# A change to a kernel

A Trainium2 kernel in raw Bass. Each change is traced through the code before it is run; then its result is given, and at the end why.

## The inputs

From the reference program:

~~~python
kernel_name = 'mk_gnn_ffn_d2_gnn_r8_8d4dd6'
~~~

The reference program's inputs, by name, type and shape:

~~~text
x: float32 [6250, 256]
src: int32 [206250]
dst: int32 [206250]
edge_attr_3: float32 [206250, 3]
L0_gnn_W: float32 [256, 256]
L0_gnn_a_src: float32 [8, 32]
L0_gnn_a_dst: float32 [8, 32]
L0_gnn_edge_W: float32 [256, 3]
L0_gnn_edge_b: float32 [256]
L0_gnn_bias: float32 [256]
L0_ffn_Wr: float32 [256, 8]
L0_ffn_br: float32 [8]
L0_ffn_ln_g: float32 [8, 256]
L0_ffn_ln_b: float32 [8, 256]
L0_ffn_W1: float32 [8, 256, 1024]
L0_ffn_b1: float32 [8, 1024]
L0_ffn_W2: float32 [8, 1024, 256]
L0_ffn_b2: float32 [8, 256]
L1_gnn_W: float32 [256, 256]
L1_gnn_attn_l: float32 [1, 8, 32]
L1_gnn_attn_r: float32 [1, 8, 32]
L1_gnn_bias: float32 [256]
L1_ffn_gate_w: float32 [256, 8]
L1_ffn_gate_b: float32 [8]
L1_ffn_w1: float32 [8, 256, 1024]
L1_ffn_b1: float32 [8, 1024]
L1_ffn_w2: float32 [8, 1024, 256]
L1_ffn_b2: float32 [8, 256]
~~~

## The kernel

This version passes the check below. Parts that the changes do not touch are left out, as marked.

~~~python
from contextlib import ExitStack
import numpy as np
import concourse.bass as bass
from concourse import mybir
F32 = mybir.dt.float32
BF16 = mybir.dt.bfloat16
I32 = mybir.dt.int32
ALU = mybir.AluOpType
ACT = mybir.ActivationFunctionType
AX_X = mybir.AxisListType.X
P = 128
N, D, E = 6250, 256, 206250
HEADS, DH = 8, 32
# ... lines 14 to 20 left out
CH = 5
BE = CH * P
HB = BE // 2
UN = 4
# ... lines 25 to 29 left out
MASKED = -1.0e30
FLOOR = -1.0e20
EPS = 1e-5
ROW = D + HEADS
PAIRS = 9
K_ENC = PAIRS * 4
def semaphores(nc, ctx, prefix):
# ... lines 37 to 40 left out
    def sem(name):
        taken.append(nc.alloc_semaphore(prefix + name))
        return taken[-1]
    ctx.callback(retire)
    return sem
def hold(eng, sem, value, passed):
    eng.wait_ge(sem, value)
    eng.sem_inc(passed, 1)
def plan_phase(nc, io, dr):
    with ExitStack() as ctx:
        sb = lambda n, s, d: ctx.enter_context(nc.sbuf_tensor("pl_" + n, s, d))
        ps = lambda n, s: ctx.enter_context(nc.psum_tensor("pl_" + n, s, F32))
        sem = semaphores(nc, ctx, "pl_")
# ... lines 54 to 89 left out
        pt = ps("pt", [P, 512])
        pb = ps("pb", [P, 512])
        pc = ps("pc", [P, 512])
        s_in, s_attr, s_pad, s_const, s_pe, s_tab = (sem(n) for n in ("in", "attr", "pad", "const", "pe", "tab"))
        s_out, s_row, s_wq, s_wg, s_bt = (sem(n) for n in ("out", "row", "wq", "wg", "bt"))
        s_pass = sem("pass")
        s_win, s_go, s_cp, s_step, s_chain, s_tile = (sem(n) for n in ("win", "go", "cp", "step", "chain", "tile"))
        s_ends, s_scan, s_final, s_parts, s_nb, s_cum, s_blk = (sem(n) for n in ("ends", "scan", "final", "parts", "nb", "cum", "blk"))
        block = ctx.enter_context(nc.Block())
        @block.gpsimd
        def _(pool):
# ... lines 101 to 114 left out
            pool.wait_ge(s_out, 32)
# ... lines 116 to 131 left out
        def _(sp):
# ... lines 133 to 146 left out
            sp.dma_start(dr["pmax"][:, :], pmax[:, :]).then_inc(s_out, 16)
            sp.dma_start(dr["smin"][:, :], smin[:, :]).then_inc(s_out, 16)
# ... lines 149 to 162 left out
            with sp.Fori(0, tiles) as u:
# ... lines 164 to 167 left out
                sp.sem_inc(s_blk, 1)
        @block.tensor
        def _(pe):
# ... lines 171 to 173 left out
            nc.tensor.transpose(pt[0:1, P:2 * P], ends[:, 1:2], ident[:, :]).then_inc(s_pe, 1)
# ... lines 175 to 179 left out
            nc.tensor.matmul(pc[:, P:2 * P], ends[:, 3:4].to_broadcast([P, P]), ident[:, :], start=True, stop=True).then_inc(s_pe, 1)
            pe.wait_ge(s_nb, 1)
            nc.tensor.matmul(pt[:, 0:WT], upper[:, :], nb[:, 3, :], start=True, stop=True)
            nc.tensor.matmul(pt[:, 8:8 + WT], allone[:, :], nb[:, 3, :], start=True, stop=True).then_inc(s_pe, 1)
# ... lines 184 to 189 left out
        def _(v):
            steps = [0]
            def done(ins):
                steps[0] += 1
                ins.then_inc(s_chain, 1)
                v.wait_ge(s_chain, steps[0])
# ... lines 196 to 260 left out
            v.sem_inc(s_cum, 1)
# ... lines 262 to 272 left out
            v.sem_inc(s_step, 1)
            tiles = v.value_load(nbi[0:1, 1:2], min_val=1, max_val=MAXB // P)
            K = 8
            with v.Fori(0, tiles) as u:
# ... lines 277 to 283 left out
                nc.vector.tensor_tensor(bw[:, 3:4], bcol[:, 0:1], winb[:, 1:2], ALU.subtract).then_inc(s_tile, 1)
                v.wait_ge(s_tile, u * K + 3)
                nc.vector.scalar_tensor_tensor(bw[:, 4:5], bw[:, 3:4], float(BE), winb[:, 0:1], ALU.mult, ALU.add).then_inc(s_tile, 1)
                nc.vector.tensor_scalar(bw[:, 5:6], bw[:, 3:4], 0.0, MASKED, ALU.is_equal, ALU.mult).then_inc(s_tile, 1)
# ... lines 288 to 292 left out
                v.sem_inc(s_bt, 1)
                v.wait_ge(s_blk, u + 1)
def node_phase(nc, io, dr, layer):
    first = layer == 0
    with ExitStack() as ctx:
        sb = lambda n, s, d: ctx.enter_context(nc.sbuf_tensor(f"n{layer}_" + n, s, d))
        ps = lambda n, s: ctx.enter_context(nc.psum_tensor(f"n{layer}_" + n, s, F32))
        sem = semaphores(nc, ctx, f"n{layer}_")
        U = 7
# ... lines 302 to 319 left out
        row = sb("row", [P, U, ROW], F32)
# ... lines 321 to 323 left out
        ps_t = ps("ps_t", [P, 2, 512])
        ps_a = ps("ps_a", [P, 2, 512])
        s_x = [sem(f"x{c}") for c in range(U)]
        s_w, s_const, s_zero, s_stat, s_var, s_std, s_xn, s_chain = (sem(n) for n in ("w", "const", "zero", "stat", "var", "std", "xn", "chain"))
        s_wt, s_wts, s_amat, s_xt, s_xts, s_h, s_hts, s_hrow, s_a, s_acp, s_pass, s_passp, s_xg, s_pa, s_nc = (
            sem(n) for n in ("wt", "wts", "amat", "xt", "xts", "h", "hts", "hrow", "a", "acp", "pass", "passp", "xg", "pa", "nc"))
        s_st = [sem(f"st{k}") for k in range(U)]
# ... lines 331 to 334 left out
        def _(sp):
# ... lines 336 to 350 left out
            for k in range(U):
                sp.sem_inc(s_st[k], 16)
            with sp.Fori(0, NT // U) as i:
                for k in range(U):
# ... lines 355 to 357 left out
                    sp.dma_start(dr["table"][bass.ds(n0, P), :], row[:, k, :]).then_inc(s_st[k], 16)
# ... lines 359 to 365 left out
        def _(pool):
# ... lines 367 to 371 left out
            nc.gpsimd.affine_select(out=amask[:, :, :], in_=amask[:, :, :], compare_op=ALU.is_ge, fill=0.0, base=0,
                                    pattern=[[P, 2], [-DH, HEADS]], channel_multiplier=1).then_inc(s_const, 1)
            pool.wait_ge(s_const, 4)
            nc.gpsimd.affine_select(out=amask[:, :, :], in_=amask[:, :, :], compare_op=ALU.is_ge, fill=0.0, base=DH - 1,
                                    pattern=[[-P, 2], [DH, HEADS]], channel_multiplier=-1).then_inc(s_const, 1)
# ... lines 377 to 379 left out
        def _(pe):
# ... lines 381 to 389 left out
            def turn(i, k):
                hold(pe, s_xg, i * U + (k + 1), s_passp)
                hold(pe, s_xts, i * U + (k + 1), s_passp)
                for c in range(2):
                    mm = nc.tensor.transpose(ps_x[:, k % 2, c * P:(c + 1) * P], xg[:, k, c * P:(c + 1) * P], ident[:, :])
                mm.then_inc(s_xt, 1)
            def project(i, k):
# ... lines 397 to 401 left out
                for o in range(2):
                    for c in range(2):
                        mm = nc.tensor.matmul(ps_t[:, k % 2, o * P:(o + 1) * P], w[:, c, o * P:(o + 1) * P], xt[:, k, c, :],
                                              start=(c == 0), stop=(c == 1))
                mm.then_inc(s_h, 1)
            def logits(i, k):
                hold(pe, s_hts, i * U + (k + 2), s_passp)
                hold(pe, s_acp, i * U + (k + 1), s_passp)
                for o in range(2):
                    mm = nc.tensor.matmul(ps_a[:, k % 2, 0:2 * HEADS], ht[:, k, o, :], amat[:, o, :], start=(o == 0), stop=(o == 1))
                mm.then_inc(s_a, 1)
            with pe.Fori(0, NT // U) as i:
                turn(i, 0)
                for k in range(U):
                    if k + 1 < U:
                        turn(i, k + 1)
# ... lines 418 to 422 left out
        def _(act):
            if first:
                act.wait_ge(s_wt, 1)
                nc.scalar.copy(w[:, :, :], ps_x[:, :, 0:D]).then_inc(s_wts, 1)
            else:
                act.wait_ge(s_w, 48)
                nc.scalar.copy(w[:, :, :], w_in[:, :, :]).then_inc(s_wts, 1)
            act.wait_ge(s_var, 1)
            nc.scalar.activation(std[:, :], var[:, :], ACT.Sqrt, bias=eps[:, 0:1]).then_inc(s_std, 1)
            act.wait_ge(s_wts, 1)
            act.sem_inc(s_xts, 1)
            act.sem_inc(s_hrow, 1)
            def copy_x(i, k):
                hold(act, s_xt, i * U + (k + 1), s_pa)
                nc.scalar.copy(xt[:, k, :, :], ps_x[:, k % 2, 0:D].rearrange("p (c n) -> p c n", c=2)).then_inc(s_xts, 1)
            def copy_h(i, k):
                hold(act, s_h, i * U + (k + 1), s_pa)
                hold(act, s_st[k], i * n_st + 16, s_pa)
                nc.scalar.copy(row[:, k, 0:D], ps_h[:, k % 2, 0:D]).then_inc(s_hrow, 1)
# ... lines 442 to 448 left out
        def _(v):
            steps = [0]
            def done(ins):
                steps[0] += 1
                ins.then_inc(s_chain, 1)
                v.wait_ge(s_chain, steps[0])
# ... lines 455 to 459 left out
            for k in range(2):
                for i in range(2):
                    done(nc.vector.tensor_scalar(amat[:, k, i * HEADS:(i + 1) * HEADS], amask[:, k, :], avec[:, k, i:i + 1], None, ALU.mult))
            v.sem_inc(s_amat, 1)
# ... lines 464 to 470 left out
            done(nc.vector.tensor_tensor(dif[:, :], st[:, :, 1], st[:, :, 4], ALU.subtract))
# ... lines 472 to 474 left out
            v.sem_inc(s_var, 1)
            v.wait_ge(s_std, 1)
            done(nc.vector.reciprocal(rstd[:, :], std[:, :]))
            v.sem_inc(s_hts, 1)
            v.sem_inc(s_acp, 1)
            def normalise(i, k):
                t = i * U + k
                nc.vector.tensor_scalar(xg[:, k, :], xs[:, bass.ds(t, 1), :], mean[:, bass.ds(t, 1)], rstd[:, bass.ds(t, 1)],
                                        ALU.subtract, ALU.mult).then_inc(s_xg, 1)
            def copy_ht(i, k):
                hold(v, s_h, i * U + (k + 1), s_pass)
                hold(v, s_st[k], i * n_st + 16, s_pass)
                nc.vector.tensor_copy(ht[:, k, :, :], ps_t[:, k % 2, 0:D].rearrange("p (c n) -> p c n", c=2)).then_inc(s_hts, 1)
            def copy_a(i, k):
                hold(v, s_a, i * U + (k + 1), s_pass)
                nc.vector.tensor_copy(wcol[:, k, :, 0], ncol[:, :])
                nc.vector.tensor_copy(wcol[:, k, :, 1], ps_a[:, k % 2, HEADS:2 * HEADS]).then_inc(s_nc, 1)
                nc.vector.tensor_copy(row[:, k, D:ROW], ps_a[:, k % 2, 0:HEADS]).then_inc(s_nc, 1)
# ... lines 493 to 504 left out
def edge_phase(nc, io, dr, layer):
    first = layer == 0
    with ExitStack() as ctx:
        sb = lambda n, s, d: ctx.enter_context(nc.sbuf_tensor(f"e{layer}_" + n, s, d))
        ps = lambda n, s: ctx.enter_context(nc.psum_tensor(f"e{layer}_" + n, s, F32))
        sem = semaphores(nc, ctx, f"e{layer}_")
        ident = sb("ident", [P, P], F32)
        hmask = sb("hmask", [P, 2, HEADS], F32)
        own_i = sb("own_i", [P, HEADS], I32)
        prow_i = sb("prow_i", [P, 1], I32)
        own = sb("own", [P, HEADS], F32)
        prow = sb("prow", [P, 1], F32)
        dstb = sb("dstb", [P, UN, BE], I32)
        idx = sb("idx", [P, UN, CH], I32)
        wc = sb("wc", [P, UN, 2], F32)
        nf = sb("nf", [P, UN], F32)
        htw = sb("htw", [P, UN, 2, WIN], F32)
        at = sb("at", [K_ENC, UN, BE], BF16)
        rows = sb("rows", [P, UN, CH, ROW], F32)
# ... lines 524 to 539 stand in the diff
        dia = sb("dia", [P, HEADS, DH], F32)
        dg = sb("dg", [P, DH], F32)
        acc = sb("acc", [P, DH], F32)
        res = sb("res", [P, 2, DH], F32)
        nbi = sb("nbi", [1, 4], I32)
        w_st = sb("w_st", [4, D], F32)
        w_rest = sb("w_rest", [4, D], F32)
        w_part = sb("w_part", [4, 3, D], BF16)
        w_enc = sb("w_enc", [K_ENC, D], BF16)
        ps_e = ps("ps_e", [P, 1024])
        ps_s = ps("ps_s", [P, 1024])
        ps_t = ps("ps_t", [P, 1024])
        ps_o = ps("ps_o", [P, 2, 512])
# ... lines 553 to 560 stand in the diff
        MAXS = MAXB // UN - 2
        def steps_of(eng):
            eng.wait_ge(s_nb, 16)
            return eng.value_load(nbi[0:1, 0:1], min_val=1, max_val=MAXS)
        block = ctx.enter_context(nc.Block())
        @block.sync
        def _(sp):
            sp.dma_start(nbi[0:1, :], dr["nblk"][:, :]).then_inc(s_nb, 16)
            if first:
                with nc.allow_non_contiguous_dma(reason="a 256 x 3 matrix transposed, once"):
                    sp.dma_start(w_st[0:3, :], io["L0_gnn_edge_W"].rearrange("o c -> c o")).then_inc(s_w, 16)
                sp.dma_start(w_st[3:4, :], io["L0_gnn_edge_b"].rearrange("(a o) -> a o", a=1)).then_inc(s_w, 16)
                sp.wait_ge(s_wp, 1)
                for k in range(3):
                    for i in range(3):
                        sp.dma_start(w_enc[12 * k + 4 * i:12 * k + 4 * i + 4, :], w_part[:, k, :]).then_inc(s_we, 16)
            def load(b, k):
                w = sp.value_load(dr["blk"][bass.ds(b, 1), 0:1], min_val=0, max_val=NW)
                e = sp.value_load(dr["blk"][bass.ds(b, 1), 1:2], min_val=0, max_val=EP - BE)
                sp.dma_start(idx[:, k, :], dr["srcp"][bass.ds(e, BE)].rearrange("(p j) -> p j", j=CH)).then_inc(s_load[k], 16)
                sp.dma_start(dstb[:, k, :], dr["dstp"][bass.ds(e, BE)].partition_broadcast(P)).then_inc(s_load[k], 16)
                sp.dma_start(wc[:, k, :], dr["wcol"].rearrange("(w t) (h c) -> w (t h) c", t=WIN, c=2)[bass.ds(w, 1), :, :]
                             .rearrange("a p c -> (a p) c")).then_inc(s_load[k], 16)
                sp.dma_start(nf[:, k:k + 1], dr["blkf"][bass.ds(b, 1), 0:1].rearrange("a c -> (a c)").partition_broadcast(P)).then_inc(s_load[k], 16)
                if first:
                    sp.dma_start(at[:, k, :], dr["attrp"][:, bass.ds(e, BE)]).then_inc(s_load[k], 16)
                    sp.dma_start(htw[:, k, :, :], dr["hT"].rearrange("(c p) n -> p c n", p=P)[:, :, bass.ds(w * WIN, WIN)]).then_inc(s_load[k], 16)
            def store(b, p):
                w = sp.value_load(dr["blk"][bass.ds(b, 1), 0:1], min_val=0, max_val=NW)
                hold(sp, s_out, b * 16 + 32, s_ps)
                hold(sp, s_fin, b + 3, s_ps)
                sp.dma_start(dr["agg"].rearrange("(w t) (h c) -> w (t h) c", t=WIN, c=DH)[bass.ds(w, 1), :, :]
                             .rearrange("a p c -> (a p) c"), res[:, p, :]).then_inc(s_out, 16)
            for k in range(UN):
                load(k, k)
            sp.sem_inc(s_out, 32)
# ... lines 597 to 603 stand in the diff
                store(steps * UN + k, k)
            for k in range(UN):
                hold(sp, s_load[k], steps * n_load + n_load, s_ps)
            hold(sp, s_out, steps * (16 * UN) + 64, s_ps)
        @block.gpsimd
        def _(pool):
            nc.gpsimd.memset(ident[:, :], 0.0).then_inc(s_const, 1)
            nc.gpsimd.memset(hmask[:, :, :], 1.0).then_inc(s_const, 1)
            pool.wait_ge(s_const, 2)
            nc.gpsimd.affine_select(out=ident[:, :], in_=ident[:, :], compare_op=ALU.not_equal, fill=1.0, base=0,
                                    pattern=[[-1, P]], channel_multiplier=1).then_inc(s_const, 1)
            nc.gpsimd.affine_select(out=hmask[:, :, :], in_=hmask[:, :, :], compare_op=ALU.is_ge, fill=0.0, base=0,
                                    pattern=[[P, 2], [-DH, HEADS]], channel_multiplier=1).then_inc(s_const, 1)
            pool.wait_ge(s_const, 4)
            nc.gpsimd.affine_select(out=hmask[:, :, :], in_=hmask[:, :, :], compare_op=ALU.is_ge, fill=0.0, base=DH - 1,
                                    pattern=[[-P, 2], [DH, HEADS]], channel_multiplier=-1).then_inc(s_const, 1)
            nc.gpsimd.iota(prow_i[:, :], pattern=[[0, 1]], base=0, channel_multiplier=1).then_inc(s_const, 1)
            nc.gpsimd.iota(own_i[:, :], pattern=[[1, HEADS]], base=0, channel_multiplier=0).then_inc(s_const, 1)
            def gather(k, turns):
                hold(pool, s_load[k], turns * n_load + n_load, s_pg)
# ... lines 624 to 647 stand in the diff
                hold(pe, s_relu, b * 2 + (half + 1), s_pp)
                cols = at[:, k, :].rearrange("k (p j) -> k j p", j=CH)
                lhs = w_enc[:, half * P:(half + 1) * P]
                nc.tensor.matmul(ps_e[:, 0:4 * P], lhs, cols[:, 0:4, :], start=True, stop=True)
                nc.tensor.matmul(ps_e[:, 4 * P:BE], lhs, cols[:, 4, :], start=True, stop=True).then_inc(s_enc, 1)
            def score(b, p):
                hold(pe, s_a, b + 1, s_pp)
                if first:
                    hold(pe, s_bd, b + 1, s_pp)
                    hold(pe, s_relu, b * 2 + 3, s_pp)
                    for half in range(2):
                        for c0, c1 in ((0, 4 * P), (4 * P, BE)):
                            nc.tensor.matmul(ps_s[:, c0:c1], bd[:, p, half, :], encr[:, p, half, c0:c1],
                                             start=(half == 0), stop=False, skip_group_check=True)
                hold(pe, s_rep, b + 1, s_pp)
                for j in range(CH):
                    mm = nc.tensor.matmul(ps_s[:, j * P:(j + 1) * P], arep[:, p, j, :, :].rearrange("p t h -> p (t h)"),
                                          ident[:, :], start=not first, stop=True, skip_group_check=True)
                mm.then_inc(s_s, 1)
            def turn(b, p):
                hold(pe, s_exp, b + 1, s_pp)
                hold(pe, s_pt, b + 1, s_pp)
                for j in range(CH):
                    mm = nc.tensor.transpose(ps_t[:, j * P:(j + 1) * P], prob[:, p, j * P:(j + 1) * P], ident[:, :])
                mm.then_inc(s_t, 1)
            def total(b, k, p):
                hold(pe, s_pt, b + 2, s_pp)
                hold(pe, s_fin, b + 1, s_pp)
                for j in range(CH):
# ... lines 677 to 715 stand in the diff
                    hold(act, s_s, b - 1, s_pa)
# ... lines 717 to 755 stand in the diff
            nc.vector.tensor_copy(prow[:, :], prow_i[:, :]).then_inc(s_init, 1)
            nc.vector.tensor_copy(own[:, :], own_i[:, :]).then_inc(s_init, 1)
            v.wait_ge(s_init, 6)
            nc.vector.tensor_scalar(own[:, :], own[:, :], prow[:, 0:1], None, ALU.is_equal).then_inc(s_init, 1)
            v.wait_ge(s_init, 7)
            if first:
                v.wait_ge(s_w, 32)
                nc.vector.tensor_copy(w_part[:, 0, :], w_st[:, :]).then_inc(s_init, 1)
                v.wait_ge(s_init, 8)
                nc.vector.tensor_tensor(w_rest[:, :], w_st[:, :], w_part[:, 0, :], ALU.subtract).then_inc(s_init, 1)
                v.wait_ge(s_init, 9)
                nc.vector.tensor_copy(w_part[:, 1, :], w_rest[:, :]).then_inc(s_init, 1)
                v.wait_ge(s_init, 10)
                nc.vector.tensor_tensor(w_rest[:, :], w_rest[:, :], w_part[:, 1, :], ALU.subtract).then_inc(s_init, 1)
                v.wait_ge(s_init, 11)
# ... lines 771 to 847 stand in the diff
FC = FF // P
DC = D // P
CAP = -(-(5 * N) // (4 * EXP))
R = 7
FMAX = 3.4028234e38
def max_blocks(top):
    return (top * N + EXP * (TB - 1)) // TB
def ffn_phases(nc, io, dr, layer, src, out):
    first = layer == 0
    top = 2 if first else 1
    nblk_max = max_blocks(top)
    n_slot = (nblk_max + 4) * TB
    n_tab = nblk_max + 8
    xb, yb = dr["xb"], dr["yb"]
    names = dict(zip(("wr", "br", "w1", "b1", "w2", "b2"),
                     ("L0_ffn_Wr", "L0_ffn_br", "L0_ffn_W1", "L0_ffn_b1", "L0_ffn_W2", "L0_ffn_b2") if first else
                     ("L1_ffn_gate_w", "L1_ffn_gate_b", "L1_ffn_w1", "L1_ffn_b1", "L1_ffn_w2", "L1_ffn_b2")))
    with ExitStack() as outer:
# ... lines 866 to 871 left out
        with ExitStack() as ctx:
            sb = lambda n, s, d: ctx.enter_context(nc.sbuf_tensor(f"r{layer}_" + n, s, d))
            ps = lambda n, s: ctx.enter_context(nc.psum_tensor(f"r{layer}_" + n, s, F32))
            sem = semaphores(nc, ctx, f"r{layer}_")
            ag = sb("ag", [P, 2, R, D], F32)
            bias = sb("bias", [P, D], F32)
# ... lines 878 to 907 left out
            s_x = [sem(f"x{c}") for c in range(R)]
            s_ag = [sem(f"ag{c}") for c in range(2)]
            s_w, s_const, s_zero, s_fill, s_sum, s_chain, s_stat, s_var, s_std, s_agu, s_xtn = (
                sem(n) for n in ("w", "const", "zero", "fill", "sum", "chain", "stat", "var", "std", "agu", "xtn"))
            s_xg, s_t, s_xT, s_l, s_lg, s_pick, s_cnt, s_slot, s_sc, s_pp, s_pa, s_pv, s_soft, s_exp, s_in = (
                sem(n) for n in ("xg", "t", "xT", "l", "lg", "pick", "cnt", "slot", "sc", "pp", "pa", "pv", "soft", "exp", "in"))
            block = ctx.enter_context(nc.Block())
            @block.sync
            def _(sp):
                sp.wait_ge(s_zero, 2)
                for c in range(R):
# ... lines 919 to 928 left out
                    if c == 0:
                        sp.dma_start(bias[:, :], io["L0_gnn_bias" if first else "L1_gnn_bias"].partition_broadcast(P)).then_inc(s_w, 16)
# ... lines 931 to 940 left out
                sp.sem_inc(s_in, 1)
            @block.gpsimd
            def _(pool):
# ... lines 944 to 947 left out
                nc.gpsimd.affine_select(out=ident[:, :], in_=ident[:, :], compare_op=ALU.not_equal, fill=1.0, base=0,
                                        pattern=[[-1, P]], channel_multiplier=1).then_inc(s_const, 1)
                nc.gpsimd.affine_select(out=upper[:, :], in_=upper[:, :], compare_op=ALU.is_ge, fill=0.0, base=-1,
                                        pattern=[[1, P]], channel_multiplier=-1).then_inc(s_const, 1)
                nc.gpsimd.iota(iota8[:, :], pattern=[[1, EXP]], base=0, channel_multiplier=0,
                               allow_small_or_imprecise_dtypes=True).then_inc(s_const, 1)
                nc.gpsimd.iota(iotan[:, :], pattern=[[P, NT]], base=0, channel_multiplier=1,
                               allow_small_or_imprecise_dtypes=True).then_inc(s_const, 1)
                nc.gpsimd.iota(blkrow[:, :], pattern=[[1, n_tab]], base=0, channel_multiplier=0,
# ... lines 957 to 965 left out
            def _(pe):
                pe.wait_ge(s_const, 8)
                pe.wait_ge(s_w, 48)
                def turn(i, k):
                    hold(pe, s_xg, i * R + (k + 1), s_pp)
                    hold(pe, s_xT, i * R + (k + 1), s_pp)
                    for c in range(DC):
                        mm = nc.tensor.transpose(ps_x[:, k % 2, c * P:(c + 1) * P], xg[:, k, c * P:(c + 1) * P], ident[:, :])
                    mm.then_inc(s_t, 1)
# ... lines 975 to 980 left out
                with pe.Fori(0, NT // R) as i:
                    turn(i, 0)
                    for k in range(R):
                        if k + 1 < R:
                            turn(i, k + 1)
# ... lines 986 to 991 left out
            def _(act):
                act.wait_ge(s_var, 1)
                nc.scalar.activation(lnv[:, 3, :], lnv[:, 1, :], ACT.Sqrt, bias=eps[:, 0:1]).then_inc(s_std, 1)
                if first:
                    act.wait_ge(s_var, 2)
                    nc.scalar.activation(lnv[:, 3, :], lnv[:, 1, :], ACT.Sqrt, bias=eps[:, 0:1]).then_inc(s_std, 1)
                act.sem_inc(s_xT, 1)
                with act.Fori(0, NT // R) as i:
                    for k in range(R):
                        hold(act, s_t, i * R + (k + 1), s_pa)
                        nc.scalar.copy(xT[:, k, :, :], ps_x[:, k % 2, 0:D].rearrange("p (c n) -> p c n", c=DC)).then_inc(s_xT, 1)
                act.wait_ge(s_soft, 1)
                nc.scalar.activation(pr[:, :, :], tmp[:, :, :], ACT.Exp).then_inc(s_exp, 1)
            @block.vector
            def _(v):
                steps = [0]
                def done(ins):
                    steps[0] += 1
                    ins.then_inc(s_chain, 1)
                    v.wait_ge(s_chain, steps[0])
# ... lines 1012 to 1021 left out
                for c in range(R):
# ... lines 1023 to 1027 left out
                    v.sem_inc(s_agu, 1)
                def stats(t0, count):
                    v.wait_ge(s_stat, count)
# ... lines 1031 to 1037 left out
                    v.sem_inc(s_var, 1)
# ... lines 1039 to 1043 left out
                with v.Fori(0, NT) as t:
                    nc.vector.tensor_scalar(xt[:, bass.ds(t, 1), :], xs[:, bass.ds(t, 1), :], lnv[:, 0, bass.ds(t, 1)],
                                            lnv[:, 4, bass.ds(t, 1)], ALU.subtract, ALU.mult).then_inc(s_xtn, 1)
# ... lines 1047 to 1051 left out
                v.sem_inc(s_lg, 1)
                with v.Fori(0, NT // R) as i:
                    for k in range(R + 1):
                        if k < R:
# ... lines 1056 to 1058 left out
                            if first:
                                hold(v, s_xg, i * R + (k + 1), s_pv)
                                t = i * R + k
                                nc.vector.tensor_scalar(xt[:, bass.ds(t, 1), :], xt[:, bass.ds(t, 1), :], lnv[:, 0, bass.ds(t, 1)],
                                                        lnv[:, 4, bass.ds(t, 1)], ALU.subtract, ALU.mult).then_inc(s_xtn, 1)
                        if k:
                            hold(v, s_l, i * R + k, s_pv)
                            nc.vector.tensor_tensor(lg[:, bass.ds(i * R + (k - 1), 1), :], ps_l[:, (k - 1) % 2:(k - 1) % 2 + 1, 0:EXP],
                                                    br[:, :].unsqueeze(1), ALU.add).then_inc(s_lg, 1)
# ... lines 1068 to 1075 left out
                v.sem_inc(s_soft, 1)
                v.wait_ge(s_exp, 1)
# ... lines 1078 to 1098 left out
                v.sem_inc(s_pick, 1)
# ... lines 1100 to 1128 left out
                v.sem_inc(s_slot, 1)
# ... lines 1130 to 1138 left out
        with ExitStack() as ctx:
            sb = lambda n, s, d: ctx.enter_context(nc.sbuf_tensor(f"x{layer}_" + n, s, d))
            ps = lambda n, s: ctx.enter_context(nc.psum_tensor(f"x{layer}_" + n, s, F32))
            sem = semaphores(nc, ctx, f"x{layer}_")
# ... lines 1143 to 1156 left out
            s_const, s_t, s_xT, s_h, s_act, s_y, s_yc, s_pp, s_pa, s_pv, s_ps = (
                sem(n) for n in ("const", "t", "xT", "h", "act", "y", "yc", "pp", "pa", "pv", "ps"))
            s_ldx = [sem(f"ldx{k}") for k in range(2)]
            s_ldw = [sem(f"ldw{k}") for k in range(2)]
            s_out = [sem(f"out{k}") for k in range(2)]
# ... lines 1162 to 1165 left out
            def _(sp):
# ... lines 1167 to 1177 left out
                for k in range(2):
                    load(k, k)
                    sp.sem_inc(s_out[k], 16)
                pairs = sp.value_load(cnt_i[0:1, 0:1], min_val=1, max_val=(nblk_max + 1) // 2)
                with sp.Fori(0, pairs) as i:
                    for k in range(2):
                        hold(sp, s_yc, i * 2 + (k + 2), s_ps)
                        load(i * 2 + (k + 2), k)
                        sp.dma_start(yb[bass.ds(i * (2 * TB) + k * TB, TB), :].rearrange("(s p) d -> p s d", p=P),
                                     y[:, k, :, :]).then_inc(s_out[k], 16)
# ... lines 1188 to 1198 left out
            def _(pe):
                pe.wait_ge(s_const, 2)
                def turn(k):
                    for c in range(DC):
                        for s in range(SUB):
                            mm = nc.tensor.transpose(ps_x[:, c, s * P:(s + 1) * P],
                                                     xin[:, k, s, :].rearrange("p (m c) -> p c m", c=DC)[:, c, :], ident[:, :])
                    mm.then_inc(s_t, 1)
# ... lines 1207 to 1230 left out
            def _(act):
                act.sem_inc(s_act, 4)
                pairs = act.value_load(cnt_i[0:1, 0:1], min_val=1, max_val=(nblk_max + 1) // 2)
                with act.Fori(0, pairs) as i:
                    for k in range(2):
                        for j in range(FC):
                            hold(act, s_h, i * (2 * FC) + (k * FC + j + 1), s_pa)
                            nc.scalar.activation(hT[:, k, j, :], ps_h[:, j % 4, 0:TB], ACT.Gelu if first else ACT.Relu,
                                                 bias=b1[:, k, j:j + 1]).then_inc(s_act, 1)
            @block.vector
            def _(v):
                def affine(k):
                    for c in range(DC):
                        if first:
                            ins = nc.vector.tensor_scalar(xT[:, k, c, :], ps_x[:, c, :], lng[:, k, c:c + 1], lnb[:, k, c:c + 1],
                                                          ALU.mult, ALU.add)
                        else:
                            ins = nc.vector.tensor_copy(xT[:, k, c, :], ps_x[:, c, :])
                    ins.then_inc(s_xT, 1)
                v.sem_inc(s_yc, 1)
                v.wait_ge(s_t, 1)
                affine(0)
                pairs = v.value_load(cnt_i[0:1, 0:1], min_val=1, max_val=(nblk_max + 1) // 2)
                with v.Fori(0, pairs) as i:
                    for k in range(2):
# ... lines 1256 to 1259 left out
                        for s in range(SUB):
                            ins = nc.vector.tensor_tensor(y[:, k, s, :], ps_y[:, s, 0:D], b2[:, k, :], ALU.add)
                        ins.then_inc(s_yc, 1)
        with ExitStack() as ctx:
            sb = lambda n, s, d: ctx.enter_context(nc.sbuf_tensor(f"c{layer}_" + n, s, d))
            sem = semaphores(nc, ctx, f"c{layer}_")
# ... lines 1266 to 1268 left out
            s_g = [sem(f"g{k}") for k in range(R)]
            s_use, s_one, s_res, s_out, s_pv, s_ps, s_z, s_fl = (sem(n) for n in ("use", "one", "res", "out", "pv", "ps", "z", "fl"))
# ... lines 1271 to 1280 left out
            def _(v):
# ... lines 1282 to 1284 left out
                with v.Fori(0, NT // R) as i:
                    for k in range(R):
                        t = i * R + k
                        row = xs[:, bass.ds(t, 1), :]
# ... lines 1289 to 1296 left out
                        else:
# ... lines 1298 to 1307 left out
                            nc.vector.tensor_tensor(row, row, g[:, k, 1:2, :], ALU.add).then_inc(s_res, 1)
                            hold(v, s_res, t + 1, s_pv)
                        v.sem_inc(s_use, 1)
            @block.sync
            def _(sp):
                rest = N - (NT - 1) * P
                for c in range(R):
                    sp.wait_ge(s_res, (c + 1) * R)
                    n = R if first or c < R - 1 else R - 1
                    sp.dma_start(out[c * R * P:(c * R + n) * P, :].rearrange("(t p) d -> p t d", p=P),
                                 xs[:, c * R:c * R + n, :]).then_inc(s_out, 16)
# ... lines 1319 to 1323 left out
    for name, shape, dt in (("pmax", [P, EC], F32), ("smin", [P, EC], F32), ("win", [WT * P, 2], F32), ("nblk", [1, 4], I32),
                            ("dstp", [EP], I32), ("srcp", [EP], I32), ("attrp", [K_ENC, EP], BF16),
                            ("blk", [MAXB, 2], I32), ("blkf", [MAXB, 1], F32),
                            ("table", [NP, ROW], F32), ("wcol", [NP, 2 * HEADS], F32), ("hT", [D, NP], F32),
                            ("agg", [NP, D], F32), ("x2", [NP, D], F32),
                            ("xb", [(max_blocks(2) + 4) * TB + 2 * P, D], F32), ("yb", [(max_blocks(2) + 4) * TB + 2 * P, D], F32)):
# ... lines 1330 to 1357 left out
~~~

## The check

Each version is built for the chip and then run in the instruction-level simulator with its race detector on. The run must end, and the outputs must be finite and agree with the reference within bounds. A version can fail by a data race, a semaphore race, a deadlock, NaN or inf, wrong values, a read of memory that it has not written, or a refusal by the build. The simulator fills memory that was never written with NaN and refuses most reads of bytes that still belong to an earlier tile.

## Change 1, to the kernel above

~~~diff
--- before.py
+++ after.py
@@ -524,16 +524,15 @@
         arep = sb("arep", [P, 2, CH, WIN, HEADS], F32)
         encr = sb("encr", [P, 2, 2, BE], F32)
         bd = sb("bd", [P, 2, 2, P], F32)
-        mask = sb("mask", [P, BE], F32)
+        mask = sb("mask", [P, 2, BE], F32)
         x = sb("x", [P, BE], F32)
         z = sb("z", [P, BE], F32)
         lk = sb("lk", [P, 2, BE], F32)
         prob = sb("prob", [P, 2, BE], F32)
         pt = sb("pt", [P, 2, BE], F32)
         mx = sb("mx", [P, 4], F32)
-        mo = sb("mo", [P, UN], F32)
+        nmo = sb("nmo", [P, UN], F32)
         negm = sb("negm", [P, UN], F32)
-        m_run = sb("m_run", [P, 1], F32)
         corr = sb("corr", [P, UN], F32)
         denb = sb("denb", [P, UN], F32)
         den = sb("den", [P, 3], F32)
@@ -553,8 +552,8 @@
         s_nb, s_const, s_w, s_wp, s_we, s_init = (sem(n) for n in ("nb", "const", "w", "wp", "we", "init"))
         s_load = [sem(f"load{k}") for k in range(UN)]
         s_rows = [sem(f"rows{k}") for k in range(UN)]
-        s_enc, s_relu, s_bd, s_s, s_a, s_lk, s_exp, s_t, s_pt, s_o, s_fin, s_st1, s_out = (
-            sem(n) for n in ("enc", "relu", "bd", "s", "a", "lk", "exp", "t", "pt", "o", "fin", "st1", "out"))
+        s_enc, s_relu, s_bd, s_s, s_a, s_lk, s_exp, s_t, s_pt, s_o, s_fin, s_out = (
+            sem(n) for n in ("enc", "relu", "bd", "s", "a", "lk", "exp", "t", "pt", "o", "fin", "out"))
         s_rep = sem("rep")
         s_v, s_pv, s_pp, s_pa, s_ps, s_pg = (sem(n) for n in ("v", "pv", "pp", "pa", "ps", "pg"))
         n_load = 16 * (6 if first else 4)
@@ -597,7 +596,7 @@
             steps = steps_of(sp)
             with sp.Fori(0, steps) as i:
                 for k in range(UN):
-                    hold(sp, s_st1, i * UN + (k + 1), s_ps)
+                    hold(sp, s_lk, i * UN + (k + 1), s_ps)
                     load(i * UN + (UN + k), k)
                     store(i * UN + k, k % 2)
             for k in range(2):
@@ -624,24 +623,23 @@
                 for j in range(CH):
                     pool.indirect_dma_start(rows[:, k, j, :], None, dr["table"][:, :],
                                             bass.IndirectOffsetOnAxis(idx[:, k, j:j + 1], 0)).then_inc(s_rows[k], 16)
-            for k in range(3):
+            for k in range(UN):
                 pool.wait_ge(s_load[k], n_load)
                 for j in range(CH):
                     pool.indirect_dma_start(rows[:, k, j, :], None, dr["table"][:, :],
                                             bass.IndirectOffsetOnAxis(idx[:, k, j:j + 1], 0)).then_inc(s_rows[k], 16)
             steps = steps_of(pool)
             with pool.Fori(0, steps) as i:
-                for q in range(UN):
-                    hold(pool, s_o, i * UN + (q + 2), s_pg)
-                    gather((q + 3) % UN, i + (q + 3) // UN)
-            for k in range(3):
+                for k in range(UN):
+                    hold(pool, s_o, i * UN + (k + 1), s_pg)
+                    gather(k, i + 1)
+            for k in range(UN):
                 hold(pool, s_rows[k], steps * (16 * CH) + 16 * CH, s_pg)
         @block.tensor
         def _(pe):
             pe.wait_ge(s_const, 7)
             if first:
                 pe.wait_ge(s_we, 16 * 9)
-            pe.sem_inc(s_o, 2)
             def enc(b, k, turns, half):
                 if half == 0:
                     hold(pe, s_load[k], turns * n_load + n_load, s_pp)
@@ -677,39 +675,38 @@
                     mm = nc.tensor.matmul(ps_o[:, p, 0:D], pt[:, p, j * P:(j + 1) * P], rows[:, k, j, 0:D],
                                           start=(j == 0), stop=(j == CH - 1))
                 mm.then_inc(s_o, 1)
-            if first:
-                for b in range(2):
-                    for half in range(2):
+            def encs(b):
+                for half in range(2):
+                    if first:
                         enc(b, b, 0, half)
+            encs(0)
             score(0, 0)
-            if first:
-                for half in range(2):
-                    enc(2, 2, 0, half)
+            encs(1)
             score(1, 1)
+            encs(2)
             turn(0, 0)
+            total(0, 0, 0)
             steps = steps_of(pe)
             with pe.Fori(0, steps) as i:
                 for q in range(UN):
+                    score(i * UN + (q + 2), q % 2)
                     if first:
                         enc(i * UN + (q + 3), (q + 3) % UN, i + (q + 3) // UN, 0)
-                    total(i * UN + q, q, q % 2)
+                    turn(i * UN + (q + 1), (q + 1) % 2)
                     if first:
                         enc(i * UN + (q + 3), (q + 3) % UN, i + (q + 3) // UN, 1)
-                    score(i * UN + (q + 2), q % 2)
-                    turn(i * UN + (q + 1), (q + 1) % 2)
-            total(steps * UN, 0, 0)
+                    total(i * UN + (q + 1), (q + 1) % UN, (q + 1) % 2)
             turn(steps * UN + 1, 1)
             total(steps * UN + 1, 1, 1)
         @block.scalar
         def _(act):
             act.sem_inc(s_relu, 1)
             act.sem_inc(s_pt, 1)
-            def relu(b, p):
-                for half in range(2):
-                    hold(act, s_enc, b * 2 + (half + 1), s_pa)
-                    if not isinstance(b, int) and half == 0:
-                        hold(act, s_s, b - 1, s_pa)
-                    nc.scalar.activation(encr[:, p, half, :], ps_e[:, 0:BE], ACT.Relu).then_inc(s_relu, 1)
+            def relu(b, p, half):
+                hold(act, s_enc, b * 2 + (half + 1), s_pa)
+                if not isinstance(b, int) and half == 0:
+                    hold(act, s_s, b - 1, s_pa)
+                nc.scalar.activation(encr[:, p, half, :], ps_e[:, 0:BE], ACT.Relu).then_inc(s_relu, 1)
             def repeat(b, k, turns, p):
                 hold(act, s_rows[k], turns * (16 * CH) + 16 * CH, s_pa)
                 if not isinstance(b, int):
@@ -717,39 +714,49 @@
                 nc.scalar.copy(arep[:, p, :, :, :], rows[:, k, :, D:ROW].unsqueeze(2).to_broadcast([P, CH, WIN, HEADS])).then_inc(s_rep, 1)
             def copy_t(b, p):
                 hold(act, s_t, b + 1, s_pa)
-                hold(act, s_o, b + 1, s_pa)
+                if not isinstance(b, int):
+                    hold(act, s_o, b - 1, s_pa)
                 nc.scalar.copy(pt[:, p, :], ps_t[:, 0:BE]).then_inc(s_pt, 1)
             def weights(b, p, k):
                 hold(act, s_lk, b + 1, s_pa)
-                nc.scalar.activation(corr[:, k:k + 1], mo[:, k:k + 1], ACT.Exp, bias=negm[:, k:k + 1])
+                nc.scalar.activation(corr[:, k:k + 1], nmo[:, k:k + 1], ACT.Exp, bias=negm[:, k:k + 1], scale=-1.0)
                 nc.scalar.activation(prob[:, p, :], lk[:, p, :], ACT.Exp, bias=negm[:, k:k + 1],
                                      accum_out=denb[:, k:k + 1]).then_inc(s_exp, 1)
-            if first:
-                relu(0, 0)
-                relu(1, 1)
+            def relus(b, p):
+                for half in range(2):
+                    if first:
+                        relu(b, p, half)
+            relus(0, 0)
             repeat(0, 0, 0, 0)
+            relus(1, 1)
             repeat(1, 1, 0, 1)
             weights(0, 0, 0)
             act.wait_ge(s_s, 1)
-            if first:
-                relu(2, 0)
+            relus(2, 0)
+            copy_t(0, 0)
             repeat(2, 2, 0, 0)
-            copy_t(0, 0)
             weights(1, 1, 1)
             steps = steps_of(act)
             with act.Fori(0, steps) as i:
                 for q in range(UN):
                     if first:
-                        relu(i * UN + (q + 3), (q + 1) % 2)
+                        relu(i * UN + (q + 3), (q + 1) % 2, 0)
+                    if q == 0:
+                        hold(act, s_t, i * UN + 2, s_pa)
+                        hold(act, s_o, i * UN + 1, s_pa)
+                        nc.scalar.copy(pt[:, 1, :], ps_t[:, 0:BE]).then_inc(s_pt, 1)
+                    else:
+                        copy_t(i * UN + (q + 1), (q + 1) % 2)
+                    if first:
+                        relu(i * UN + (q + 3), (q + 1) % 2, 1)
                     repeat(i * UN + (q + 3), (q + 3) % UN, i + (q + 3) // UN, (q + 1) % 2)
-                    copy_t(i * UN + (q + 1), (q + 1) % 2)
                     weights(i * UN + (q + 2), q % 2, (q + 2) % UN)
             copy_t(steps * UN + 1, 1)
         @block.vector
         def _(v):
             nc.vector.memset(acc[:, :], 0.0).then_inc(s_init, 1)
             nc.vector.memset(den[:, :], 0.0).then_inc(s_init, 1)
-            nc.vector.memset(m_run[:, :], 0.0).then_inc(s_init, 1)
+            nc.vector.memset(negm[:, :], 0.0).then_inc(s_init, 1)
             v.wait_ge(s_const, 7)
             nc.vector.tensor_single_scalar(prow_i[:, :], prow_i[:, :], HEADS - 1, ALU.bitwise_and).then_inc(s_init, 1)
             v.wait_ge(s_init, 4)
@@ -771,77 +778,99 @@
                 nc.vector.tensor_copy(w_part[:, 2, :], w_rest[:, :]).then_inc(s_wp, 1)
             v.sem_inc(s_a, 1)
             v.sem_inc(s_fin, 2)
-            def diagonal(b, k, turns, p):
+            def diagonal(k, turns, p):
                 hold(v, s_load[k], turns * n_load + n_load, s_pv)
                 for half in range(2):
                     ins = nc.vector.tensor_tensor(bd[:, p, half, :].rearrange("p (t h) -> p t h", h=HEADS),
                                                   htw[:, k, half, :].unsqueeze(2).to_broadcast([P, WIN, HEADS]),
                                                   hmask[:, half, :].unsqueeze(1).to_broadcast([P, WIN, HEADS]), ALU.mult)
                 ins.then_inc(s_bd, 1)
-            V1, V2 = 8, 6
-            VB = V1 + V2
-            def score(b, k, turns, p, base):
+            FIN, SCO = 6, 6
+            def counted(base):
                 n = [0]
-                def own_step(ins, wait=True):
+                def did(ins):
+                    ins.then_inc(s_v, 1)
                     n[0] += 1
-                    ins.then_inc(s_v, 1)
-                    if wait:
-                        hold(v, s_v, base + n[0], s_pv)
-                if not first:
-                    hold(v, s_load[k], turns * n_load + n_load, s_pv)
-                own_step(nc.vector.tensor_scalar(mask[:, :].rearrange("p (j e) -> p j e", j=CH), dstb[:, k, :].rearrange("p (e j) -> p j e", j=CH), wc[:, k, 0:1], MASKED, ALU.not_equal, ALU.mult))
+                    return base + n[0]
+                return n, did
+            def need(count):
+                hold(v, s_v, count, s_pv)
+            def masks(k, turns, p):
+                hold(v, s_load[k], turns * n_load + n_load, s_pv)
+                return nc.vector.tensor_scalar(mask[:, p, :], dstb[:, k, :], wc[:, k, 0:1], MASKED, ALU.not_equal, ALU.mult)
+            def by_chunk(row):
+                return row.rearrange("p (e j) -> p j e", j=CH)
+            def chunks(row):
+                return row.rearrange("p (j e) -> p j e", j=CH)
+            def step(b, k, turns, p, base, sums):
+                n, did = counted(base)
+                kn, kp, kf = (k + 1) % UN, (k - 1) % UN, (k - 2) % UN
+                if sums:
+                    hold(v, s_o, b - 1, s_pv)
+                    c_dia = did(nc.vector.tensor_tensor(dia[:, :, :], ps_o[:, p, 0:D].rearrange("p (h c) -> p h c", h=HEADS),
+                                                        own[:, :].unsqueeze(2).to_broadcast([P, HEADS, DH]), ALU.mult))
+                    c_den = did(nc.vector.scalar_tensor_tensor(den[:, 0:1], den[:, 0:1], corr[:, kf:kf + 1], denb[:, kf:kf + 1], ALU.mult, ALU.add))
+                did(masks(kn, turns if k + 1 < UN else turns + 1, 1 - p))
+                if sums:
+                    need(c_den)
+                    c_dg = did(nc.vector.tensor_reduce(dg[:, :], dia[:, :, :].rearrange("p h c -> p c h"), AX_X, ALU.add))
+                    c_pos = did(nc.vector.tensor_scalar(den[:, 1:2], den[:, 0:1], 1e-10, None, ALU.max))
+                    if first:
+                        diagonal(kn, turns if k + 1 < UN else turns + 1, 1 - p)
                 hold(v, s_s, b + 1, s_pv)
                 nc.vector.tensor_tensor_reduce(
-                    out=x[:, :], in0=ps_s[:, 0:BE], in1=mask[:, :], scale=1.0, scalar=3.0 * MASKED,
+                    out=chunks(x[:, :]), in0=chunks(ps_s[:, 0:BE]), in1=by_chunk(mask[:, p, :]), scale=1.0, scalar=3.0 * MASKED,
                     op0=ALU.add, op1=ALU.max, accum_out=mx[:, 0:1]).then_inc(s_a, 1)
+                if sums:
+                    need(c_pos)
+                    c_rec = did(nc.vector.reciprocal(den[:, 2:3], den[:, 1:2]))
+                    c_acc = did(nc.vector.scalar_tensor_tensor(acc[:, :], acc[:, :], corr[:, kf:kf + 1], dg[:, :], ALU.mult, ALU.add))
                 hold(v, s_a, b + 2, s_pv)
-                own_step(nc.vector.tensor_scalar(mx[:, 1:2], mx[:, 0:1], wc[:, k, 1:2], None, ALU.add), wait=False)
-                own_step(nc.vector.tensor_scalar(z[:, :], x[:, :], wc[:, k, 1:2], 0.2, ALU.add, ALU.mult), wait=False)
-                own_step(nc.vector.tensor_tensor(mo[:, k:k + 1], m_run[:, :], nf[:, k:k + 1], ALU.add))
-                own_step(nc.vector.scalar_tensor_tensor(mx[:, 2:3], mx[:, 1:2], 0.2, mx[:, 1:2], ALU.mult, ALU.max))
-                own_step(nc.vector.scalar_tensor_tensor(m_run[:, :], mx[:, 2:3], FLOOR, mo[:, k:k + 1], ALU.max, ALU.max))
-                own_step(nc.vector.tensor_scalar(negm[:, k:k + 1], m_run[:, :], -1.0, None, ALU.mult), wait=False)
-                own_step(nc.vector.scalar_tensor_tensor(lk[:, p, :], x[:, :], wc[:, k, 1:2], z[:, :], ALU.add, ALU.max))
-                assert n[0] == V1
-                v.sem_inc(s_lk, 1)
-                v.sem_inc(s_st1, 1)
+                c_mx = did(nc.vector.tensor_scalar(mx[:, 1:2], mx[:, 0:1], wc[:, k, 1:2], -1.0, ALU.add, ALU.mult))
+                c_z = did(nc.vector.tensor_scalar(z[:, :], x[:, :], wc[:, k, 1:2], 0.2, ALU.add, ALU.mult))
+                need(c_mx)
+                c_mo = did(nc.vector.tensor_tensor(nmo[:, k:k + 1], negm[:, kp:kp + 1], nf[:, k:k + 1], ALU.subtract))
+                c_lm = did(nc.vector.scalar_tensor_tensor(mx[:, 2:3], mx[:, 1:2], 0.2, mx[:, 1:2], ALU.mult, ALU.min))
+                if sums:
+                    need(c_acc)
+                    hold(v, s_out, b * 16 - 16, s_pv)
+                    nc.vector.tensor_scalar(res[:, p, :], acc[:, :], den[:, 2:3], None, ALU.mult).then_inc(s_fin, 1)
+                need(c_z)
+                did(nc.vector.scalar_tensor_tensor(lk[:, p, :], x[:, :], wc[:, k, 1:2], z[:, :], ALU.add, ALU.max))
+                need(c_lm)
+                nc.vector.scalar_tensor_tensor(negm[:, k:k + 1], mx[:, 2:3], -FLOOR, nmo[:, k:k + 1], ALU.min, ALU.min).then_inc(s_lk, 1)
+                assert n[0] == SCO + (FIN if sums else 0), n
             def finish(b, p, k, base):
-                n = [0]
-                def own_step(ins, wait=True):
-                    n[0] += 1
-                    ins.then_inc(s_v, 1)
-                    if wait:
-                        hold(v, s_v, base + n[0], s_pv)
-                hold(v, s_o, b + 3, s_pv)
+                n, did = counted(base)
+                hold(v, s_o, b + 1, s_pv)
                 hold(v, s_out, b * 16 + 16, s_pv)
-                own_step(nc.vector.tensor_tensor(dia[:, :, :], ps_o[:, p, 0:D].rearrange("p (h c) -> p h c", h=HEADS),
-                                                 own[:, :].unsqueeze(2).to_broadcast([P, HEADS, DH]), ALU.mult), wait=False)
-                own_step(nc.vector.scalar_tensor_tensor(den[:, 0:1], den[:, 0:1], corr[:, k:k + 1], denb[:, k:k + 1], ALU.mult, ALU.add))
-                own_step(nc.vector.tensor_reduce(dg[:, :], dia[:, :, :].rearrange("p h c -> p c h"), AX_X, ALU.add), wait=False)
-                own_step(nc.vector.tensor_scalar(den[:, 1:2], den[:, 0:1], 1e-10, None, ALU.max))
-                own_step(nc.vector.reciprocal(den[:, 2:3], den[:, 1:2]), wait=False)
-                own_step(nc.vector.scalar_tensor_tensor(acc[:, :], acc[:, :], corr[:, k:k + 1], dg[:, :], ALU.mult, ALU.add))
-                assert n[0] == V2
+                did(nc.vector.tensor_tensor(dia[:, :, :], ps_o[:, p, 0:D].rearrange("p (h c) -> p h c", h=HEADS),
+                                            own[:, :].unsqueeze(2).to_broadcast([P, HEADS, DH]), ALU.mult))
+                c_den = did(nc.vector.scalar_tensor_tensor(den[:, 0:1], den[:, 0:1], corr[:, k:k + 1], denb[:, k:k + 1], ALU.mult, ALU.add))
+                need(c_den)
+                did(nc.vector.tensor_reduce(dg[:, :], dia[:, :, :].rearrange("p h c -> p c h"), AX_X, ALU.add))
+                c_pos = did(nc.vector.tensor_scalar(den[:, 1:2], den[:, 0:1], 1e-10, None, ALU.max))
+                need(c_pos)
+                did(nc.vector.reciprocal(den[:, 2:3], den[:, 1:2]))
+                c_acc = did(nc.vector.scalar_tensor_tensor(acc[:, :], acc[:, :], corr[:, k:k + 1], dg[:, :], ALU.mult, ALU.add))
+                need(c_acc)
                 nc.vector.tensor_scalar(res[:, p, :], acc[:, :], den[:, 2:3], None, ALU.mult).then_inc(s_fin, 1)
             if first:
-                diagonal(0, 0, 0, 0)
-                diagonal(1, 1, 0, 1)
-            score(0, 0, 0, 0, 0)
+                diagonal(0, 0, 0)
+                diagonal(1, 0, 1)
+            masks(0, 0, 0).then_inc(s_v, 1)
+            step(0, 0, 0, 0, 1, False)
             if first:
-                hold(v, s_s, 1, s_pv)
-                diagonal(2, 2, 0, 0)
-            score(1, 1, 0, 1, V1)
+                diagonal(2, 0, 0)
+            step(1, 1, 0, 1, 1 + SCO, False)
             steps = steps_of(v)
+            before = 1 + 2 * SCO
             with v.Fori(0, steps) as i:
                 for q in range(UN):
-                    k = (q + 2) % UN
-                    base = i * (UN * VB) + (q * VB + 2 * V1)
-                    if first:
-                        diagonal(None, (k + 1) % UN, i + (q + 3) // UN, (q + 1) % 2)
-                    finish(i * UN + q, q % 2, q, base)
-                    score(i * UN + (q + 2), k, i + (q + 2) // UN, q % 2, base + V2)
+                    step(i * UN + (q + 2), (q + 2) % UN, i + (q + 2) // UN, q % 2,
+                         i * (UN * (FIN + SCO)) + (q * (FIN + SCO) + before), True)
             for q in range(2):
-                finish(steps * UN + q, q, q, steps * (UN * VB) + (2 * V1 + q * V2))
+                finish(steps * UN + q, q, q, steps * (UN * (FIN + SCO)) + (before + q * FIN))
 TB = 256
 SUB = TB // P
 EXP, FF = 8, 1024
~~~

### Trace

1. The hunks in order.
   - Buffers: `mask` becomes `[P, 2, BE]`. `mo` and `m_run` give way to `nmo`, and `negm` keeps a slot per k.
   - Semaphores: `s_st1` is gone.
   - SP: the refill of slot k waits on `s_lk`.
   - Pool: four prologue gathers, then gather(k, i+1) after `s_o >= 4i+k+1`.
   - PE: the `s_o` pre-increment of 2 is removed, and encs, score, turn and total are reordered.
   - ACT: relu is split by half, `copy_t` waits `s_o` b-1, and the `corr` Exp takes `nmo` with scale -1.
   - DVE: `negm` is zeroed and `masks` runs one block ahead. `step` merges score with the finish of block b-2, and its counts on `s_v` are new.

2. Space. `mask` grows by 2560 bytes per partition. The large edge buffers are rows 21120, dstb 10240, encr 10240, at 5120, arep 5120 and mask 5120, with lk, prob and pt at 5120 each. Adding x, z, bd and the small ones leaves the total under 100 KiB. Space closes.

3. Sign algebra. `mx1 = -(mx0 + wc1)` and `mx2 = min(0.2*mx1, mx1)`, which is minus the leaky value. `nmo = negm[kp] - nf` is minus the old `mo`, and `negm = min(mx2, -FLOOR, nmo)` is minus the old maximum. `corr = exp(-nmo + negm)` equals the old `exp(mo - m)`. Step 0 reads `negm[:, 3:4]`, zeroed by the memset and covered by `v.wait_ge(s_init, 4)`. Values agree.

4. Mask layout. The mask is now stored in edge order 5e+j, and the reduce reads `by_chunk(mask)` as (j, e) against chunks of `ps_s` and `x`. Element (j, e) meets `dstb` 5e+j, as before. All three patterns have shape [P, 5, 128].

5. Counts on `s_v`. masks(0) gives 1. Step 0 has base 1 and six counted instructions, ending at 7. Step 1 has base 7 = 1+SCO and ends at 13 = `before`. With sums: dia +1, den +2, mask +3, dg +4, pos +5, rec +6, acc +7, mx +8, z +9, nmo +10, mx2 +11, lk +12, so n = 12. At i=1, q=0 the base is 61 = 13 + 4*12. Each `finish` counts 6. The asserts hold.

6. Output sums and `s_o`. total(b) now brings `s_o` to b+1. Step b waits b-1, so block b-2 is complete; `finish` waits b+1. total(b) waits `s_fin >= b+1`: 2 initial plus b-1 finishes, so block b-2 has been read from `ps_o[p]`. For `res`, step 4 waits `s_out >= 48`, which is 32 plus store 0. Store 1 itself waits 48 before issue, so no mixed increments meet that wait.

7. Could PE and ACT lock? Prologue:
   - score(0) needs relus(0) (`s_relu` 3) and repeat(0).
   - score(1) needs `s_a` 2 from step 0, relus(1) and repeat(1), both before weights(0).
   - turn(0) needs weights(0).
   - total(0) needs copy_t(0), `s_pt` 2.

   First trip, q=0: score(2) needs `s_bd` 3, which is diagonal(2) before step 1. enc(3,0) needs `s_relu` 7, already reached. turn(1) needs weights(1). enc(3,1) needs 8, from relu(3,0), which ACT issues first. total(1) needs `s_pt` 3 and `s_fin` 2. Slot 1's total(2) needs `s_fin` 3 from step 2, which from PE needs only `s_o` 1 and `s_s` 3. A middle trip, i=1, q=0, repeats this shifted by 4: ACT holds `s_t` 6 and `s_o` 5, and total(4) was issued at q=3 of i=0. The tail turn and total of 4*steps+1 meet `copy_t(steps * UN + 1, 1)`. No cycle.

8. Gathers and loads. Gather of block b+4 follows total(b), which follows the ACT repeat and PE reads of rows[k]. The SP refill after `s_lk` b+1 overwrites idx, dstb, wc, nf, at and htw. mask(b) and diagonal(b) precede step b's reduce, enc and repeat precede score(b), and gather b precedes the repeat. Step 3 needs load 4, issued after `s_lk` 1; step 4 needs load 5, issued after store 0, which needs `s_fin` 3 from step 2. Pool waits for four `s_rows` at the end. This closes.

9. Does `s_lk` on the `negm` write also cover `lk`, written one instruction earlier? The Trainium skill's PSUM page calls the Vector queue strict FIFO. The kernel rests on the same completion rule in `diagonal`, where only the second half increments `s_bd`. `negm[kp]` is read in the next step after `hold(v, s_a, b + 2, s_pv)`, whose increment comes from a later Vector instruction. lk[p] rewritten in step b+2 follows `s_o` b+1, hence weights(b).

10. Same-engine reads after writes, since the counted waits were rewritten. In a step with sums: dg after `need(c_den)`, which covers dia; rec after `need(c_pos)`; acc after dg, also covered by c_pos; res after `need(c_acc)`; mx2 after `need(c_mx)`; lk after `need(c_z)`; negm after `need(c_lm)`. mask[1-p], count +3, is covered by `need(c_pos)`. In step 0, mask[1] has count 2, covered by `need(c_mx)`, which is 3.

11. What covers mask[0] for step 0? `masks(0, 0, 0).then_inc(s_v, 1)` writes it and makes `s_v` 1. `step(0, 0, 0, 0, 1, False)` then runs `did(masks(kn, ...))` on mask[1] after a wait on `s_load[1]`, then `hold(v, s_s, b + 1, s_pv)` with value 1, then the reduce with `in1=by_chunk(mask[:, p, :])`, p = 0. No `need(1)` stands between.

12. Could `s_s >= 1` carry the order? score(0) on PE waits `s_a` 1 (a plain `v.sem_inc` before), `s_bd` 1 (diagonal(0), before the mask), `s_relu` 3 and `s_rep` 1. The ACT waits behind those come from PE and the gathers. None follows the mask write, and `s_load[1]` comes from a DMA. The first wait on `s_v` is `need(c_mx)`, after the reduce. The removed `own_step` waited for this count before the reduce. The write and read are therefore unordered by any semaphore, in both layers.

13. How serious is it? The Trainium skill's VectorE page says the DRAIN does not make a same-engine read-after-write safe, and also measures that one intervening DVE op removes the stale read. masks(1) is such an op, so values on silicon may well be right. The race detector judges ordering, and `sem_inc` inside `hold` is no completion signal for the mask write.

14. A second uncovered pair. Step 0's `lk` reads `x` with count 7 unwaited, and step 1's reduce writes `x` after `s_s` 2, which depends only on step 0's reduce. This is a write after a read on a FIFO engine. In the loop `need(c_den)` of the next step covers it.

15. Weighing. Algebra, counts, slots and cross-engine chains hold, and no deadlock appears. A concrete gap is the first mask: written, then read by the reduce on the same engine with no wait between. It is met in the first block of the edge phase on every schedule. The forecast is a data race there; the doubt is whether the detector accepts queue order with one instruction in between.

Verdict before the run: it fails with a data race (chance of passing: 39 in 100).

### Result

The version failed with a data race.

~~~text
RaceCondition: Single-core race (core 0)
READ(e0_mask) without proper synchronization with prior op WRITE(e0_mask) which is DVE instruction #481, but this READ is only synchronized with DVE instructions through #478.
Prior Instruction I-2858 : DVE TensorScalarPtr out=[dt.float32@e0_mask_set:[[1280, 128], [1, 640]]] in=[dt.int32@e0_dstb_set:[[2560, 128], [1, 640]], dt.float32@e0_wc_set:[[8, 128], [1, 1]], -1000000000000000000000000000000] op0=AluOpType.not_equal reverse0=False op1=AluOpType.mult reverse1=False apply_transpose=False is_tensor_scalar_addr=False is_scalar_tensor_tensor=False is_tensor_tensor_scan=False negate_second_output=False  update:S[e0_v]++1
Current Instruction I-2864 : DVE TENSOR_TENSOR_REDUCE_ADD_MAX out=[dt.float32@e0_x_set:[[640, 128], [1, 640]], dt.float32@e0_mx_set:[[4, 128], [1, 1]]] in=[dt.float32@e0_ps_s_set:[[1024, 128], [1, 640]], dt.float32@e0_mask_set:[[1280, 128], [1, 5], [5, 128]], -3000000000000000300000000000000, 1] isa_opcode=175 verify=True op_name=TENSOR_TENSOR_REDUCE_ADD_MAX rd1_en=True subdim=0 shape=CustomDveShape.STT imm2=0.0 row=1 perf_max=0 stateful=False 
~~~

## Trying a fix

Step 11 found it: WRITE #481 is `masks(0, 0, 0)`, and I-2864 is step 0's reduce, synchronized only through #478. A wait for `base` before the reduce supplies the order: 1 covers `mask[0]`; in step 1, 7 also closes step 14's `x` reuse.

~~~diff
--- before.py
+++ after.py
@@ -818,4 +818,6 @@
                     if first:
                         diagonal(kn, turns if k + 1 < UN else turns + 1, 1 - p)
+                if not sums:
+                    need(base)
                 hold(v, s_s, b + 1, s_pv)
                 nc.vector.tensor_tensor_reduce(
~~~

`need(base)` waits for 1 in step 0 and 7 in step 1. Both counts come from Vector instructions already issued, so neither can deadlock, and no count or assert changes. The later mask increment follows the counted ones on the same queue. Steps with sums already have `need(c_den)` before the reduce. The remaining risk is a race or a layout fault in the rewritten loop that the early stop hid; the recount finds none. Chance of passing: 82 in 100.

The patched version passed the check.

The run confirms that the patch removes the reported race: the check passed on the first try, no fault behind it showed, and the patched version was not run on a chip. The wait for 1 holds the first reduce until `mask[0]` is written. The wait for 7 orders step 1's reduce after step 0's `lk`; no run tested either wait alone, so the need for the second is not proven.

## Why change 1 failed

The deciding rule comes from the message: queue order on the Vector engine is not synchronization, so a read needs a wait or an explicit drain that orders it after the completion of the write; such a wait can be on the write's own increment, on that of a later Vector compute instruction, or through another engine that waited for one of these. Before the change, `own_step` waited on the mask's own count before the reduce. After it, the steps with `sums` true have `need(c_den)` there, and the first two steps had no wait on `s_v` before the reduce. Step 1's mask was already covered by step 0's `need(c_mx)`; step 0's mask was covered by nothing.

On a chip, the Trainium skill's VectorE page says DRAIN does not make such a read safe, but measured that one intervening DVE op removes the stale read. masks(1) is such an op, so probably only the checker objects; not run.

The trace in hindsight. Steps 11 and 12 decided it, and the message bears both out. It also settles the doubt in step 15: one instruction in between does not satisfy the detector. The recount of step 5 holds: 1, 7 and 13, then 12 per step with sums. Step 14's second pair, step 0's `lk` reading `x` against step 1's reduce, was not reported; the patched version orders it, since `need(base)` is then `need(7)`. The closings on deadlock, slots and `s_lk` agree with the passing run in the simulator.

To carry over. When a per-instruction wait is replaced by counted waits shared between a steady path and a prologue path, check each branch separately: on each, find the wait, direct or through a chain, that orders every same-engine write before the first read of it.
